# A change to a kernel

A Trainium2 kernel in raw Bass. Each change is traced through the code before it is run; then its result is given, and at the end why.

## The inputs

From the reference program:

~~~python
kernel_name = 'mk_gnn_resnorm_d1_gnn_r8_fce729'
_drawn_inputs = setup_inputs
def setup_inputs(seed: int=0):
    np.random.seed(seed)
    _w = jnp.asarray
    def _rec_inputs():
        import jax
        import jax.numpy as jnp
        _gk = jax.random.key(seed)
        x = -8.776e-05 + 1 * jax.random.normal(jax.random.fold_in(_gk, 1), (6250, 512), jnp.float32)
        _s = jax.random.randint(jax.random.fold_in(_gk, 2), (50000,), 0, 6250, jnp.int32)
        _d = jax.random.randint(jax.random.fold_in(_gk, 3), (50000,), 0, 6250, jnp.int32)
        _loop = jnp.arange(6250, dtype=jnp.int32)
        src = jnp.concatenate([_s, _d, _loop])
        dst = jnp.concatenate([_d, _s, _loop])
        _o = jnp.argsort(dst, stable=True)
        src = src[_o]
        dst = dst[_o]
        return (x, src, dst)
    x, src, dst = _rec_inputs()
    def _L0_gnn_setup():
        import jax, jax.numpy as jnp
        import numpy as np
        N_NODES = 1250
        N_EDGES = 20000
        D_IN = 512
        D_HID = 512
        D_OUT = 512
        def _gcn_norm(edge_index, n_nodes):
            loop = jnp.arange(n_nodes, dtype=edge_index.dtype)
            src = jnp.concatenate([edge_index[0], loop])
            dst = jnp.concatenate([edge_index[1], loop])
            deg = jax.ops.segment_sum(jnp.ones_like(dst, dtype=jnp.float32), dst, num_segments=n_nodes)
            dinv = jnp.where(deg > 0, jax.lax.rsqrt(jnp.maximum(deg, 1.0)), 0.0)
            norm = dinv[src] * dinv[dst]
            return (src, dst, norm)
        def _gcn_conv(x, W, b, src, dst, norm, n_nodes):
            xw = x @ W
            msg = xw[src] * norm[:, None]
            out = jax.ops.segment_sum(msg, dst, num_segments=n_nodes)
            return out + b
        key = jax.random.key(seed)
        ks = jax.random.split(key, 8)
        x = jax.random.normal(ks[0], (N_NODES, D_IN), dtype=jnp.float32)
        edge_index = jax.random.randint(ks[1], (2, N_EDGES), 0, N_NODES, dtype=jnp.int64)
        def glorot(k, fan_in, fan_out):
            s = jnp.sqrt(6.0 / (fan_in + fan_out))
            return jax.random.uniform(k, (fan_in, fan_out), dtype=jnp.float32, minval=-s, maxval=s)
        W1 = glorot(ks[2], D_IN, D_HID)
        W2 = glorot(ks[3], D_HID, D_OUT)
        W3 = glorot(ks[4], D_OUT, D_OUT)
        b1 = jnp.zeros((D_HID,), jnp.float32)
        b2 = jnp.zeros((D_OUT,), jnp.float32)
        b3 = jnp.zeros((D_OUT,), jnp.float32)
        return {'x': x, 'edge_index': edge_index, 'W1': W1, 'b1': b1, 'W2': W2, 'b2': b2, 'W3': W3, 'b3': b3}
    _L0_gnn_all = _L0_gnn_setup()
    _L0_gnn_in = {k: v for k, v in _L0_gnn_all.items() if k in ('W1', 'b1', 'W2', 'b2', 'W3', 'b3')}
    del _L0_gnn_all
    return {'x': x, 'src': src, 'dst': dst, 'L0_gnn_W1': _L0_gnn_in['W1'], 'L0_gnn_b1': _L0_gnn_in['b1'], 'L0_gnn_W2': _L0_gnn_in['W2'], 'L0_gnn_b2': _L0_gnn_in['b2'], 'L0_gnn_W3': _L0_gnn_in['W3'], 'L0_gnn_b3': _L0_gnn_in['b3']}
def setup_inputs(seed=0):
    import zlib
    import numpy as np
    out = dict(_drawn_inputs(seed))
    spreads = {'L0_gnn_b1': (0.0, 0.1), 'L0_gnn_b2': (0.0, 0.1), 'L0_gnn_b3': (0.0, 0.1)}
    factors = {}
    for name, (base, spread) in spreads.items():
        noise = np.random.default_rng([zlib.crc32(name.encode()), seed]).standard_normal(out[name].shape)
        drawn = base * np.exp(spread * noise) if base else spread * noise
        out[name] = jnp.asarray(drawn.astype(out[name].dtype))
    for name, factor in factors.items():
        out[name] = (out[name] * factor).astype(out[name].dtype)
    return out
~~~

## The kernel

This version passes the check below. Parts that the changes do not touch are left out, as marked.

~~~python
from contextlib import ExitStack
import concourse.bass as bass
from concourse import mybir
F32 = mybir.dt.float32
I32 = mybir.dt.int32
F32R = mybir.dt.float32r
BF16 = mybir.dt.bfloat16
U8 = mybir.dt.uint8
ALU = mybir.AluOpType
ACT = mybir.ActivationFunctionType
AX = mybir.AxisListType
P = 128
EPS = 1e-5
LAYERS = 3
CPQ = 4
# ... lines 16 to 18 left out
CPW = 3
CPG = CPW * CPQ
RING_QUADS = 5
# ... lines 22 to 27 stand in the diff
ASLOTS = 5
WIDE_SLOTS = 3
WINDOW = 8
# ... lines 31 to 39 left out
def gcn_three_layers_resnorm(nc, x, src, dst, W1, b1, W2, b2, W3, b3, out):
    N, D = x.shape
    E = src.shape[0]
    FB = D // P
    TILES = -(-N // P)
    LAST = N - (TILES - 1) * P
    LIST_STEPS = -(-E // (P * CPS))
    LIST_GROUPS = LIST_STEPS * CPS // LPG
    LIST_CHUNKS = LIST_STEPS * CPS
    ROW_BLOCKS = -(-LIST_CHUNKS // P)
    COLS = ROW_BLOCKS * P
# ... lines 51 to 54 left out
    X_BATCH = 4
# ... lines 56 to 58 left out
    X_BATCHES = (TILES - 1) // X_BATCH
# ... lines 60 to 65 left out
    EDGES = E - N
# ... lines 67 to 78 stand in the diff
    ALL_QUADS = len(QUAD)
    GROUP_AT = [sum(layer < l for layer, own in GROUP) for l in range(LAYERS + 1)]
    QUAD_AT = [sum(GROUP[g][0] < l for g, a in QUAD) for l in range(LAYERS + 1)]
    QUADS_TO = [sum(h <= g for h, a in QUAD) for g in range(ALL_GROUPS)]
    LAYER_QUADS = [QUAD_AT[l + 1] - QUAD_AT[l] for l in range(LAYERS)]
    DENSE_QUADS = LAYER_QUADS[1]
    BLOCKS = (TILES - 1) // BLOCK + 1
    UNITS = BLOCKS * DENSE
    WINDOWS = DENSE * P // WINDOW
    WPT = P // WINDOW
    WIN_BLOCKS = -(-WINDOWS // P)
# ... lines 90 to 97 stand in the diff
    RING = STORE_QUADS * CPQ
    LOOP_TILES = TILES - 2
# ... lines 100 to 110 left out
    UNIT_QUAD = [unit_quads(layer) for layer in range(LAYERS)]
    def load_quads(quads):
        at = [-1] * (BLOCK + 1)
# ... lines 114 to 117 left out
    LOAD_QUAD = [load_quads(quads) for quads in UNIT_QUAD]
# ... lines 119 to 124 stand in the diff
        return [k for k in range(TILES) if SPLIT_QUAD[layer][k] == q]
# ... lines 126 to 140 stand in the diff
    SHARE = -(-E // P)
# ... lines 142 to 161 left out
    assert (TILES - 1) % BLOCK == 0 and DENSE > 3 * BLOCK - 2 and YSLOTS == 2 * BLOCK and WINDOWS <= 512 and WIDTH <= 512
# ... lines 163 to 168 stand in the diff
    y_dram = [nc.dram_tensor(f"y{l}_dram", [TILES * P, D], F32, kind="Internal").ap() for l in range(LAYERS)]
    with ExitStack() as ctx:
        def sb(name, shape, dt):
            return ctx.enter_context(nc.sbuf_tensor(name, shape, dt))
        def sem(name):
            return ctx.enter_context(nc.semaphore(name))
        acc = sb("acc", [P, (TILES + 1) * D], F32)
        kept = sb("kept", [P, 2, COLS], I32)
        src_idx = kept[:, 0, :]
        lo_f = kept[:, 1, :].bitcast(F32)
        idx_stage = sb("idx_stage", [P, CPS], I32)
# ... lines 180 to 186 stand in the diff
        place_iota = sb("place_iota", [P, P], F32)
# ... lines 188 to 193 left out
        near_at = sb("near_at", [P, SHARE // NEAR], F32)
# ... lines 195 to 201 stand in the diff
        deg = sb("deg", [P, 3, TILES], F32)
        ln = sb("ln", [P, 12], F32)
# ... lines 204 to 223 stand in the diff
        x_sb = w2_sb[:, 0, :]
        turned_sb = w2_sb[:, 1, :]
# ... lines 226 to 307 left out
        y_parts = [rows.rearrange("p (c n) -> p c n", c=2)
# ... lines 309 to 314 stand in the diff
        assert len(y_rows) == len(y_parts) == YSLOTS and ASLOTS * a_words + y_words <= spare_words
        cut_extra, cut_spare = cutter(extra, extra_words), cutter(spare, spare_words)
# ... lines 317 to 319 left out
        v_hot = cut_extra(2 * 2 * WIDTH // 2).bitcast(BF16).rearrange("p (b h n) -> p b h n", b=2, h=2)
        lo_hot = cut_spare(2 * 2 * P // 2).bitcast(BF16).rearrange("p (b h n) -> p b h n", b=2, h=2)
# ... lines 322 to 330 left out
        before_win = cut_extra(P)
# ... lines 332 to 337 stand in the diff
        line_from = kept[:, :, :].rearrange("p k n -> p (k n)").bitcast(F32)
# ... lines 339 to 343 left out
        ps = ctx.enter_context(nc.psum_tensor("ps", [P, 8, 512], F32))
        ORDER_BANK, TURN_BANK, PRODUCT_BANK, DEG_BANK = 4, 4, 5, 7
        LAST_TURN_BANKS, LAST_PRODUCT_BANK = (4, 6), 2
# ... lines 347 to 354 stand in the diff
# ... lines 355 to 370 left out
        low_spread = sem("low_spread")
# ... lines 372 to 376 left out
        w_loaded = sem("w_loaded")
        x_all_loaded = sem("x_all_loaded")
        dve_done = sem("dve_done")
# ... lines 380 to 396 left out
        y0_stored = sem("y0_stored")
        groups_ready = sem("groups_ready")
# ... lines 399 to 409 left out
        added = sem("added")
        tile_staged = sem("tile_staged")
        tile_turned = sem("tile_turned")
        turn_copied = sem("turn_copied")
        tile_multiplied = sem("tile_multiplied")
        h_ready = sem("h_ready")
        y_ready = sem("y_ready")
# ... lines 417 to 429 left out
        win_values = sem("win_values")
# ... lines 431 to 434 left out
        win_kept = sem("win_kept")
        a_stored = [sem(f"a_stored{k}") for k in range(2)]
# ... lines 437 to 440 left out
# ... lines 441 to 446 stand in the diff
# ... lines 447 to 473 left out
        def units_before(layer, b):
# ... lines 475 to 480 stand in the diff
            return isinstance(v, int) and v == value
        def node_rows(dram, t, a, rows):
            return dram[bass.ds(P * t + a, rows), :]
# ... lines 484 to 487 left out
        def tile_of(t):
            return acc[:, bass.ds(D * t, D)]
        @block.sync
        def _(sp):
# ... lines 492 to 515 left out
            for t, w in ((w2_sb, W2), (w3_sb, W3)):
# ... lines 517 to 523 stand in the diff
            sp.wait_ge(tail_zeroed, 1)
            for a, rows in LAST_PARTS:
                sp.dma_start(acc[a:a + rows, (TILES - 1) * D:TILES * D], x[whole + a:whole + a + rows, :]).then_inc(x_all_loaded, 16)
# ... lines 527 to 537 left out
            def load_and_finish(t):
# ... lines 539 to 543 left out
                for a, rows in parts_of(t):
                    sp.dma_start(node_rows(out, t, a, rows), row_sb[a:a + rows, :]).then_inc(o_stored, 16)
            def tile_work(layer, t):
                if layer < LAYERS - 1:
# ... lines 548 to 553 stand in the diff
                        sp.wait_ge(win_kept, WPT * (t + 1))
                        sp.dma_start(a_dram[P * t:P * (t + 1), :], a_tiles[t % 2]).then_inc(a_stored[t % 2], 16)
# ... lines 556 to 580 left out
            def store_rows(layer, t):
# ... lines 582 to 585 left out
                else:
                    load_x(k + 1)
                    sp.wait_ge(o_ready, k + 1)
                    sp.dma_start(node_rows(out, t, 0, P), row_sb[:, :]).then_inc(o_stored, 16)
# ... lines 590 to 595 stand in the diff
                if layer == 1:
                    for k in range(2):
                        sp.wait_ge(a_stored[k], 16 * ((DENSE + 1 - k) // 2))
                    sp.wait_ge(tile_multiplied, TILES)
                for u in range(ASLOTS):
# ... lines 601 to 606 stand in the diff
# ... lines 607 to 632 left out
            with order_holds(sp):
# ... lines 634 to 640 left out
                for layer in range(LAYERS):
# ... lines 642 to 648 left out
# ... lines 649 to 654 stand in the diff
                for k in range(X_BATCHES):
# ... lines 656 to 661 left out
        def _(pool):
# ... lines 663 to 706 left out
            def gather_quad(n):
# ... lines 708 to 714 left out
                if n == 0:
                    pool.wait_ge(src_ready, 1)
                    pool.wait_ge(groups_ready, 1)
# ... lines 718 to 724 stand in the diff
# ... lines 725 to 754 left out
        def _(pe):
# ... lines 756 to 821 left out
            def weight_step(k):
# ... lines 823 to 835 left out
# ... lines 836 to 842 stand in the diff
# ... lines 843 to 847 left out
            def turn_lines():
# ... lines 849 to 858 left out
                for k in range(CPQ):
# ... lines 860 to 865 stand in the diff
# ... lines 866 to 877 left out
            def place_group(g):
# ... lines 879 to 882 left out
                if g > 0:
                    pe.wait_ge(added, 2 * g)
# ... lines 885 to 893 stand in the diff
            def turn_tile(t):
                pe.wait_ge(tile_staged, t + 1)
                if not is_static(t, 0):
                    pe.wait_ge(turn_copied, t)
# ... lines 898 to 909 stand in the diff
# ... lines 910 to 913 left out
            def turn_windows(k):
# ... lines 915 to 919 left out
# ... lines 920 to 944 stand in the diff
                bank = DENSE_BANKS[n % 2]
# ... lines 946 to 967 left out
# ... lines 968 to 986 stand in the diff
# ... lines 987 to 1036 left out
        def _(act):
# ... lines 1038 to 1064 left out
            def keep_turned(t):
                act.wait_ge(tile_turned, t + 1)
                if not is_static(t, 0):
                    act.wait_ge(tile_multiplied, t)
                act.activation(turned_sb, ps[:, TURN_BANK, :], ACT.Copy).then_inc(turn_copied, 1)
            def scale_rows(layer, t, h=h_sb, turn=None):
                act.wait_ge(h_ready, (layer * TILES + 1) + (t if turn is None else turn))
# ... lines 1072 to 1077 stand in the diff
                if not is_static(t, 0):
# ... lines 1079 to 1093 left out
            def copy_slots(g):
                rows = LAST_ROWS if own_of(g) == GROUPS - 1 else P
                act.wait_ge(summed, QUADS_TO[g])
# ... lines 1097 to 1110 stand in the diff
                    act.wait_ge(y_loaded[n % YSLOTS], 16 * loads_of(n % YSLOTS, layer, tile))
                if slot_users(layer, tile) > 0:
# ... lines 1113 to 1118 stand in the diff
                act.wait_ge(a_loaded[n % ASLOTS], 16 * (n // ASLOTS + 1))
# ... lines 1120 to 1122 left out
            def dense_layer(layer):
# ... lines 1124 to 1130 left out
                for q in range(DENSE_QUADS):
# ... lines 1132 to 1141 left out
                    for t in finished_at(layer, q):
                        if layer == LAYERS - 1:
                            std(TURN_OF[layer][t])
                        else:
                            scale_rows(layer, t, h_sb, TURN_OF[layer][t])
# ... lines 1147 to 1161 stand in the diff
                for k in range(2):
# ... lines 1163 to 1194 left out
        def _(dve):
            count = [0]
            def link(ins):
                count[0] += 1
                ins.then_inc(dve_done, 1)
                dve.wait_ge(dve_done, count[0])
            def mark(ins):
                count[0] += 1
                ins.then_inc(dve_done, 1)
            def caught_up():
                dve.wait_ge(dve_done, count[0])
# ... lines 1206 to 1280 left out
            def check_rest():
# ... lines 1282 to 1289 left out
                mark(dve.tensor_scalar(broken[:, 2:3], broken[:, 2:3], -float(P - 1), None, ALU.add))
# ... lines 1291 to 1299 stand in the diff
                caught_up()
# ... lines 1301 to 1339 left out
            def keep_lines():
# ... lines 1341 to 1348 left out
                dve.tensor_scalar(src_idx[:, 0:CHUNKS], line_vals, (1 << SRC_BITS) - 1, None, ALU.bitwise_and).then_inc(src_ready, 1)
# ... lines 1350 to 1355 stand in the diff
                firsts = ps[:, GROUP_BANK, 0:CHUNKS // CPW]
# ... lines 1357 to 1367 left out
                mark(dve.tensor_copy(slot_place[:, :], slot_i))
# ... lines 1369 to 1374 stand in the diff
                dve.wait_ge(sqrt_done, 1)
# ... lines 1376 to 1403 left out
            def add_group(g, units=0):
# ... lines 1405 to 1409 left out
                if units > 0:
                    dve.wait_ge(dense_added, units)
                own = own_of(g)
# ... lines 1413 to 1425 stand in the diff
            def norm_rows(t, last=None, turn=None):
# ... lines 1427 to 1438 left out
                dve.tensor_tensor(row, row, ps[:, X_BANK, :] if last is None else last_x[last], ALU.add).then_inc(ln_step, 1)
# ... lines 1440 to 1446 stand in the diff
                dve.tensor_scalar(ln[:, 8:9], ln[:, 7:8], EPS, None, ALU.add).then_inc(ln_step, 1)
# ... lines 1448 to 1490 left out
            def value_windows():
# ... lines 1492 to 1511 left out
                dve.tensor_tensor(v_win, v_win, keep_win, ALU.mult).then_inc(win_values, 1)
            def keep_columns(k):
# ... lines 1514 to 1520 stand in the diff
                if w >= 2:
                    dve.wait_ge(win_built, w - 1)
                for h in range(2):
                    at = h * WINDOWS + w
                    dve.tensor_scalar(lo_hot[:, w % 2, h, :], v_iota[:, HALF:HALF + P], lo_cols[:, at:at + 1], None, ALU.is_equal)
# ... lines 1526 to 1539 stand in the diff
                n = TILES * (layer - 1) + tile
# ... lines 1541 to 1546 stand in the diff
                dve.wait_ge(added, 2 * groups)
# ... lines 1548 to 1579 left out
# ... lines 1580 to 1591 stand in the diff
# ... lines 1592 to 1662 left out
def kernel(**inputs):
# ... lines 1664 to 1670 stand in the diff
        arrays[f"in_{name}_dram"] = a
        aps.append(nc.dram_tensor(f"in_{name}_dram", a.shape, mybir.dt.from_np(a.dtype), kind="ExternalInput").ap())
# ... lines 1673 to 1676 left out
~~~

## The check

Each version is built for the chip and then run in the instruction-level simulator with its race detector on. The run must end, and the outputs must be finite and agree with the reference within bounds. A version can fail by a data race, a semaphore race, a deadlock, NaN or inf, wrong values, a read of memory that it has not written, or a refusal by the build. The simulator fills memory that was never written with NaN and refuses most reads of bytes that still belong to an earlier tile.

## Change 1, to the kernel above

~~~diff
--- before.py
+++ after.py
@@ -22,6 +22,12 @@
 STORE_QUADS = 7
 DENSE = 17
 DENSE_SPARE = 700
+EARLY_DENSE = 6
+PAIR = 2
+Y0_SLOTS = 4
+A0_SLOTS = 4
+WIDE0_SLOTS = 2
+BOUNDARY = 3
 FIRST_SOURCE = 16
 BLOCK = 4
 YSLOTS = 8
@@ -67,12 +73,15 @@
     USED = -(-EDGES // P)
     GROUPS = -(-USED // CPG)
     CHUNKS = GROUPS * CPG
-    DENSE_GROUPS = (P * (EDGES // N) * DENSE - DENSE_SPARE) // (P * CPG)
+    def dense_groups(tiles):
+        return (P * (EDGES // N) * tiles - DENSE_SPARE) // (P * CPG)
+    DENSE_GROUPS, EARLY_GROUPS = dense_groups(DENSE), dense_groups(EARLY_DENSE)
     DENSE_EDGES = DENSE_GROUPS * CPG * P
     DENSE_CHUNKS = DENSE_GROUPS * CPG + DENSE
+    EARLY_CHUNKS = EARLY_GROUPS * CPG + EARLY_DENSE
     def quad_chunks(own, a):
         return [c for c in range(own * CPG + a, (own + 1) * CPG, CPW) if c < USED]
-    FIRST = [0, DENSE_GROUPS, DENSE_GROUPS]
+    FIRST = [EARLY_GROUPS, DENSE_GROUPS, DENSE_GROUPS]
     GROUP = [(layer, own) for layer in range(LAYERS) for own in range(FIRST[layer], GROUPS)]
     QUAD = [(g, a) for g, (layer, own) in enumerate(GROUP) for a in range(CPW) if quad_chunks(own, a)]
     ALL_GROUPS = len(GROUP)
@@ -90,8 +99,15 @@
     WIDTH = TILES * WINDOW
     HALF = WIDTH // 2
     TILES_UP = 1 << (TILES - 1).bit_length()
-    WIN_AT = 22
-    WIN_QUADS = LAYER_QUADS[0] - WIN_AT - 4
+    WIN_AT = 11
+    WIN_PACE = 3
+    EARLY_WINDOWS = EARLY_DENSE * WPT
+    REST_AT = WIN_AT + EARLY_WINDOWS // WIN_PACE + 1
+    REST_QUADS = LAYER_QUADS[0] - REST_AT - 6
+    PAIRS0 = (TILES + PAIR - 1) // PAIR
+    UNITS0 = PAIRS0 * EARLY_DENSE
+    UNITS0_FROM = REST_AT + 5
+    UNITS0_TO = LAYER_QUADS[0] - 6 - 3 * EARLY_DENSE
     UNITS_FROM = 2
     UNITS_TO = [0, DENSE_QUADS - 6, DENSE_QUADS - 24]
     LAST_TO = DENSE_QUADS - 3
@@ -119,6 +135,15 @@
     SPLIT_QUAD = [[-1, 0, 0, 1, 1] + [q + 2 for q in quads[BLOCK + 1:]] for quads in LOAD_QUAD]
     BLOCK_OF = [b for b in range(BLOCKS) for _ in block_of(b)]
     LAST_GROUP = [min(GROUPS - 1, (P * (EDGES // N) * (t + 1) + SPARE - 1) // (P * CPG)) for t in range(TILES)]
+    def pair_of(b):
+        return range(PAIR * b, min(PAIR * b + PAIR, TILES))
+    UNIT0_QUAD = [UNITS0_FROM + (UNITS0_TO - UNITS0_FROM) * u // UNITS0 for u in range(UNITS0)]
+    LOAD0_QUAD = [UNITS0_FROM - 4 if b < 2 else UNIT0_QUAD[(b - 1) * EARLY_DENSE - 1] + 1 for b in range(PAIRS0)]
+    SPLIT0_QUAD = [UNITS0_FROM - 2 if b < 2 else LOAD0_QUAD[b] + 1 for b in range(PAIRS0)]
+    def units0_at(q):
+        return [u for u in range(UNITS0) if UNIT0_QUAD[u] == q]
+    def splits0_at(q):
+        return [k for k in range(TILES) if SPLIT0_QUAD[k // PAIR] == q]
     def units_at(layer, q):
         return [u for u in range(UNITS) if UNIT_QUAD[layer][u] == q]
     def splits_at(layer, q):
@@ -126,15 +151,24 @@
     def first_quad(layer, own):
         return QUAD.index((GROUP.index((layer, own)), 0)) - QUAD_AT[layer]
     def finish_quads(layer):
-        dense = DENSE if layer > 0 else 0
-        sparse = [(first_quad(layer, LAST_GROUP[t] + 1) + (2 if layer == 0 else 0), 0, t) for t in range(dense, LOOP_TILES)]
-        return sorted(sparse + [(UNIT_QUAD[layer][UNITS - DENSE + t] + 1, 1, t) for t in range(dense)])
+        if layer > 0:
+            sparse = [(first_quad(layer, LAST_GROUP[t] + 1), 0, t) for t in range(DENSE, LOOP_TILES)]
+            return sorted(sparse + [(UNIT_QUAD[layer][UNITS - DENSE + t] + 1, 1, t) for t in range(DENSE)])
+        ready = sorted([(first_quad(0, LAST_GROUP[t] + 1) + 2, 0, t) for t in range(EARLY_DENSE, LOOP_TILES)]
+                       + [(UNIT0_QUAD[UNITS0 - EARLY_DENSE + t] + 3, 1, t) for t in range(EARLY_DENSE)])
+        found, at = [], -2
+        for q, late, t in ready:
+            at = max(q, at + 2)
+            found.append((at, late, t))
+        return sorted(found)
     FINISH = [finish_quads(layer) for layer in range(LAYERS)]
     TURN_OF = [{t: k for k, (q, late, t) in enumerate(finish)} for finish in FINISH]
     def finished_at(layer, q):
         return [t for at, late, t in FINISH[layer] if at == q]
     def window_quad(w):
-        return WIN_AT + WIN_QUADS * w // WINDOWS
+        if w < EARLY_WINDOWS:
+            return WIN_AT + w // WIN_PACE
+        return REST_AT + REST_QUADS * (w - EARLY_WINDOWS) // (WINDOWS - EARLY_WINDOWS)
     def windows_at(q):
         return [w for w in range(WINDOWS) if window_quad(w) == q]
     LINE_CONSTS = 6
@@ -163,6 +197,9 @@
     assert all(sorted(t for q, late, t in finish) == list(range(LOOP_TILES)) for finish in FINISH)
     assert all(LAST_GROUP[t] + 1 < GROUPS for t in range(LOOP_TILES)) and window_quad(WINDOWS - 1) < LAYER_QUADS[0] - 1
     assert all(q < LAYER_QUADS[layer] for layer in range(LAYERS) for q, late, t in FINISH[layer]) and EARLY[0] >= DENSE
+    assert all(abs(a[0] - b[0]) > 1 for a, b in zip(FINISH[0], FINISH[0][1:])) and len(pair_of(0)) == PAIR and Y0_SLOTS == 2 * PAIR
+    assert all(len(windows_at(q)) <= WIDE0_SLOTS for q in UNIT0_QUAD) and REST_AT + 2 < UNITS0_FROM and (TILES - 1) % PAIR == 0
+    assert 0 < EARLY_GROUPS and (EARLY_GROUPS + BOUNDARY) * CPG >= EARLY_DENSE * (EDGES // N + 1) + BOUNDARY * CPW
     assert FAR > 0 and (P - 2) * SHARE + SHARE + PAIR_REACH <= E and LAST_SHARE < LINE
     lines_dram = nc.dram_tensor("lines_dram", [P * LINE, 1], I32, kind="Internal").ap()
     a_dram = nc.dram_tensor("a_dram", [DENSE * P, TILES * P], U8, kind="Internal").ap()
@@ -180,7 +217,8 @@
         mask = sb("mask", [P, 2, GROUPS], F32)
         own_slot = sb("own_slot", [P, 1], F32)
         group_tile = sb("group_tile", [1, GROUPS], I32)
-        row_sb = sb("row_sb", [P, D], F32)
+        mask0 = sb("mask0", [P, 2, BOUNDARY], F32)
+        first_tiles = sb("first_tiles", [1, BOUNDARY], F32)
         h_sb = sb("h_sb", [P, D], F32)
         ident = sb("ident", [P, P], F32)
         ones = sb("ones", [P, P], F32)
@@ -195,7 +233,7 @@
         share = sb("share", [P, 4], F32)
         line_idx = sb("line_idx", [P, LINE_BLOCKS, PAIRS], I32)
         tile_first = sb("tile_first", [P, TILES], F32)
-        broken = sb("broken", [P, 12], F32)
+        broken = sb("broken", [P, 13], F32)
         unordered = sb("unordered", [1, 1], I32)
         dinv = sb("dinv", [P, TILES], F32)
         dinv_sum = sb("dinv_sum", [P, TILES], F32)
@@ -204,20 +242,24 @@
         with ExitStack() as shared:
             def first(name, shape, dt):
                 return shared.enter_context(nc.sbuf_tensor(name, shape, dt))
+            row_sb = first("row_sb", [P, D], F32)
+            y0_words = first("y0_words", [P, 4, D], F32)
             onehot = first("onehot", [P, STORE_QUADS, CPQ, P], F32)
             ring = first("ring", [P, RING, D], F32)
             w2_sb = first("w2_sb", [P, FB, D], F32)
             w123 = first("w123", [P, FB, D], F32)
             bias = first("bias", [P, LAYERS, D], F32)
         y_words = 2 * D
+        wide0 = sb("wide0", [P, WIDE0_SLOTS, PAIR * P], F32R)
+        y0_rows = sb("y0_rows", [P, 4, D], F32R)
         sb("below_dense", [P, STORE_QUADS * CPQ * P - y_words], F32)
         dense_last = sb("dense_last", [P, y_words], F32R)
         sb("ring_rows", [P, RING_QUADS * CPQ, D], F32)
         dense_first = sb("dense_first", [P, (RING - RING_QUADS * CPQ) * D], F32R)
-        sb("x_rows", [P, D], F32)
+        x_rows = sb("x_rows", [P, D], F32R)
         wide_a = sb("wide_a", [P, WIDE_SLOTS, D], F32R)
         dense_next = sb("dense_next", [P, 3 * y_words], F32R)
-        sb("above_dense", [P, D], F32)
+        above_dense = sb("above_dense", [P, D], F32R)
         assert RING - RING_QUADS * CPQ == 2 * (YSLOTS - 4) and WIDE_SLOTS == FB - 1
         wT, w23, w1_sb = (ring[:, CPS + k * FB:CPS + (k + 1) * FB, :] for k in range(3))
         w3_sb = w123
@@ -309,6 +351,11 @@
                    for rows in [dense_first[:, k * y_words:(k + 1) * y_words] for k in range(4)]
                    + [dense_next[:, k * y_words:(k + 1) * y_words] for k in range(3)] + [dense_last[:, :]]]
         a_slots = [spare[:, k * a_words:(k + 1) * a_words].bitcast(U8) for k in range(ASLOTS)]
+        y0_high = [y0_rows[:, 0, :], y0_rows[:, 2, :], x_rows[:, :], above_dense[:, :]]
+        y0_low = [y0_rows[:, 1, :], y0_rows[:, 3, :], wide_a[:, 1, :], wide_a[:, 2, :]]
+        y0_raw = [y0_words[:, 1, :], y0_words[:, 3, :], w2_sb[:, 2, :], w2_sb[:, 3, :]]
+        a0_slots = [src_idx[:, CHUNKS:CHUNKS + PAIR * P // 4].bitcast(U8)]
+        assert CHUNKS + PAIR * P // 4 <= COLS
         free_rows = y_rows[(TILES * (LAYERS - 1) - 1 - BLOCK) % YSLOTS]
         last_x = [free_rows[:, 0, :], bias[:, 2, :]]
         last_row = [row_sb, free_rows[:, 1, :]]
@@ -332,6 +379,9 @@
         win_sums = cut_spare(2 * DENSE)
         own_tile, own_node, win_first, win_limit = (cut_spare(WIN_BLOCKS) for _ in range(4))
         win_idx = cut_spare(WIN_BLOCKS).bitcast(I32)
+        a0_slots += [before_win[:, k * PAIR * P // 4:(k + 1) * PAIR * P // 4].bitcast(U8) for k in range(2)]
+        a0_slots += [cut_spare(PAIR * P // 4).bitcast(U8)]
+        assert len(a0_slots) == A0_SLOTS and len(y0_low) == Y0_SLOTS and WIDE0_SLOTS * PAIR * P == D
         spare_rows = w1_sb.rearrange("p k n -> p (k n)")
         moving, sign = (spare_rows[:, k * LINE:(k + 1) * LINE].bitcast(I32) for k in range(2))
         owner = spare_rows[:, 0:LINE_BLOCKS * P * PAIRS]
@@ -347,8 +397,9 @@
         LIST_BANK, OWNER_BANK, HIGH_BANK = 2, 7, 0
         X_BANK, BIAS_BANK, IOTA_BANK = 4, 5, 7
         GROUP_BANK, PLACE_BANK = 4, 2
-        SLOT_AT = 3 * P
-        BUILD_BANK, BUILD_BANKS, DENSE_BANKS = 6, (6, 3), (3, 6)
+        SLOT_AT, FIRST_AT = 3 * P, 3 * P
+        BUILD_BANK, DENSE_BANKS = 5, (3, 6)
+        TURN_BANKS = (BUILD_BANK, 6)
         iota_ps = ps[:, IOTA_BANK, 2 * P:3 * P]
         turned = ps[:, :, :].rearrange("p b n -> p (b n)")
         consts_ready = sem("consts_ready")
@@ -441,6 +492,17 @@
         split_ready = sem("split_ready")
         dense_done = sem("dense_done")
         dense_added = sem("dense_added")
+        b3_loaded = sem("b3_loaded")
+        first_ready = sem("first_ready")
+        first_spread = sem("first_spread")
+        mask0_ready = sem("mask0_ready")
+        a0_loaded = [sem(f"a0_loaded{k}") for k in range(A0_SLOTS)]
+        a0_ready = sem("a0_ready")
+        y0_loaded = [sem(f"y0_loaded{k}") for k in range(Y0_SLOTS)]
+        high0_ready = sem("high0_ready")
+        split0_ready = sem("split0_ready")
+        dense0_done = sem("dense0_done")
+        dense0_added = sem("dense0_added")
         any_places = sem("any_places")
         any_counted = sem("any_counted")
         any_staged = sem("any_staged")
@@ -475,6 +537,8 @@
             return (layer - 1) * UNITS + b * DENSE
         def slot_users(layer, tile):
             return units_before(layer, BLOCK_OF[tile - YSLOTS] + 1) if tile >= YSLOTS else units_before(layer, 0)
+        def units0_before(k):
+            return max(0, k // PAIR - 1) * EARLY_DENSE
         def landed(n):
             return 16 * sum(len(chunks_of(m)) for m in range(n % RING_QUADS, n + 1, RING_QUADS) if not closes_layer(m))
         def is_static(v, value):
@@ -517,7 +581,6 @@
                 sp.dma_start(t[:, :, :], w.rearrange("(k p) n -> p k n", p=P)).then_inc(w_loaded, 16)
             for l, b in enumerate((b1, b2)):
                 sp.dma_start(b_row[0:1, l, :], b.rearrange("(a d) -> a d", a=1)).then_inc(w_loaded, 16)
-            sp.dma_start(bias[:, 2, :], b3.rearrange("(a d) -> a d", a=1).broadcast_to([P, D])).then_inc(w_loaded, 16)
             whole = (TILES - 1) * P
             sp.dma_start(acc[:, 0:(TILES - 1) * D].rearrange("p (t d) -> p t d", d=D),
                          x[0:whole, :].rearrange("(t p) d -> p t d", p=P)).then_inc(x_all_loaded, 16)
@@ -548,6 +611,36 @@
                     store(layer, t)
                 else:
                     load_and_finish(t)
+            def load_b3():
+                sp.dma_start(bias[:, 2, :], b3.rearrange("(a d) -> a d", a=1).broadcast_to([P, D])).then_inc(b3_loaded, 16)
+            def load_y0(k):
+                if k == 0:
+                    sp.wait_ge(y0_stored, 16 * (X_BATCHES + 1))
+                    sp.wait_ge(win_values, 1)
+                if units0_before(k) > 0:
+                    sp.wait_ge(dense0_done, units0_before(k))
+                sp.dma_start(y0_raw[k % Y0_SLOTS], node_rows(y_dram[0], k, 0, P)).then_inc(y0_loaded[k % Y0_SLOTS], 16)
+            def load_a0(u):
+                b, t = divmod(u, EARLY_DENSE)
+                if u == 0:
+                    for k in range(2):
+                        sp.wait_ge(a_stored[k], 16 * ((EARLY_DENSE + 1 - k) // 2))
+                if u >= A0_SLOTS:
+                    sp.wait_ge(a0_ready, u - A0_SLOTS + 1)
+                width = P * len(pair_of(b))
+                sp.dma_start(a0_slots[u % A0_SLOTS][:, 0:width],
+                             a_dram[P * t:P * (t + 1), P * PAIR * b:P * PAIR * b + width]).then_inc(a0_loaded[u % A0_SLOTS], 16)
+            def load_dense0(q):
+                for b in range(PAIRS0):
+                    if LOAD0_QUAD[b] == q:
+                        for k in pair_of(b):
+                            load_y0(k)
+                if q == UNITS0_FROM - 2:
+                    for u in range(A0_SLOTS):
+                        load_a0(u)
+                for u in range(A0_SLOTS, UNITS0):
+                    if UNIT0_QUAD[u - A0_SLOTS] == q:
+                        load_a0(u)
             def store_a(q):
                 for t in range(DENSE):
                     if window_quad(WPT * t + WPT - 1) + 1 == q:
@@ -590,6 +683,7 @@
             def first_layer():
                 for q in range(LAYER_QUADS[0]):
                     store_a(q)
+                    load_dense0(q)
                     for t in finished_at(0, q):
                         store_rows(0, t)
             def start_dense(layer):
@@ -601,6 +695,8 @@
                     load_a(layer, u)
                 if layer == 1:
                     sp.wait_ge(bias_spread, 1)
+                    sp.wait_ge(dense0_done, UNITS0)
+                    load_b3()
                 sp.wait_ge(y_early, 16 * BLOCK * layer)
                 for k in range(1, BLOCK + 1):
                     load_y(layer, k)
@@ -649,6 +745,7 @@
                     if layer == 0:
                         start_dense(layer + 1)
             with sp.Else():
+                load_b3()
                 load_w1()
                 sp.wait_ge(src_padded, 1)
                 load_list(any_src, src, src_loaded)
@@ -718,7 +815,7 @@
                 if n == QUADS:
                     pool.wait_ge(w_copied, W_STEPS)
                     window_consts()
-                if n == WIN_AT - 8:
+                if n == WIN_AT - 1:
                     gather_windows()
                 if n >= RING_QUADS:
                     pool.wait_ge(summed, n - RING_QUADS + 1)
@@ -836,7 +933,7 @@
                 else:
                     i = k - 3 * FB - 4
                     product(lambda j: wT[:, j, i * P:(i + 1) * P], w23, 3 * FB + 4)
-            pe.wait_ge(w_loaded, 16 * 5)
+            pe.wait_ge(w_loaded, 16 * 4)
             for k in range(FB):
                 weight_step(k)
             with pe.Fori(0, COUNTS // 2) as m:
@@ -860,6 +957,9 @@
                     mm = pe.matmul(ps[k * WIDE:(k + 1) * WIDE, IOTA_BANK, SLOT_AT:SLOT_AT + GROUPS], ones[0:1, 0:WIDE],
                                    lo_f[0:1, k * CPW:CHUNKS:CPG], start=True, stop=True, tile_position=(0, k * WIDE))
                 mm.then_inc(slots_ready, 1)
+                pe.wait_ge(first_ready, 1)
+                pe.matmul(ps[:, GROUP_BANK, FIRST_AT:FIRST_AT + BOUNDARY], ones[0:1, :], first_tiles[0:1, :],
+                          start=True, stop=True).then_inc(first_spread, 1)
             def sum_quad(n):
                 r, (g, a) = n % RING_QUADS, QUAD[n]
                 layer = layer_of(g)
@@ -885,9 +985,15 @@
                 pe.matmul(ps[:, PLACE_BANK, :], place_hot[0:rows, g % 2, :], slots[0:rows, g % 2, :],
                           start=True, stop=True).then_inc(placed, 1)
             def turn_done_tile(t):
-                pe.wait_ge(added, 2 * (LAST_GROUP[t] + 1))
-                if t > 0:
-                    pe.wait_ge(turn_copied, t)
+                turn = TURN_OF[0][t]
+                if t < EARLY_DENSE:
+                    pe.wait_ge(dense0_added, UNITS0 - EARLY_DENSE + t + 1)
+                    pe.wait_ge(added, 2 * BOUNDARY)
+                else:
+                    pe.wait_ge(added, 2 * (GROUP.index((0, LAST_GROUP[t])) + 1))
+                if turn > 0:
+                    pe.wait_ge(turn_copied, turn)
+                    pe.wait_ge(h_ready, turn)
                 for k in range(FB):
                     mm = pe.transpose(ps[:, TURN_BANK, k * P:(k + 1) * P], acc[:, D * t + k * P:D * t + (k + 1) * P], ident[:, :])
                 mm.then_inc(tile_turned, 1)
@@ -898,12 +1004,12 @@
                 for k in range(FB):
                     mm = pe.transpose(ps[:, TURN_BANK, k * P:(k + 1) * P], row_sb[:, k * P:(k + 1) * P], ident[:, :])
                 mm.then_inc(tile_turned, 1)
-            def multiply_tile(t):
+            def multiply_tile(t, bank=PRODUCT_BANK):
                 pe.wait_ge(turn_copied, t + 1)
                 if not is_static(t, 0):
                     pe.wait_ge(h_ready, t)
                 for k in range(FB):
-                    mm = pe.matmul(ps[:, PRODUCT_BANK, :], turned_sb[:, k * P:(k + 1) * P], w123[:, k, :],
+                    mm = pe.matmul(ps[:, bank, :], turned_sb[:, k * P:(k + 1) * P], w123[:, k, :],
                                    start=(k == 0), stop=(k == FB - 1))
                 mm.then_inc(tile_multiplied, 1)
             def sum_starts():
@@ -920,25 +1026,37 @@
                 for h in range(2):
                     for b in range(WIN_BLOCKS):
                         width = min(P, WINDOWS - P * b)
-                        mm = pe.transpose(ps[:, BUILD_BANKS[h], P * b:P * b + width],
+                        mm = pe.transpose(ps[:, TURN_BANKS[h], P * b:P * b + width],
                                           rows[0:width, b, h * P:(h + 1) * P], ident[0:width, 0:width])
                 mm.then_inc(win_turned, 1)
             def build_window(w):
                 pe.wait_ge(win_hot, w + 1)
-                if w > 1:
-                    pe.wait_ge(win_kept, w - 1)
+                if w > 0:
+                    pe.wait_ge(win_kept, w)
                 for h in range(2):
-                    mm = pe.matmul(ps[:, BUILD_BANKS[w % 2], 0:WIDTH], lo_hot[:, w % 2, h, :], v_hot[:, w % 2, h, :], start=(h == 0), stop=(h == 1))
+                    mm = pe.matmul(ps[:, BUILD_BANK, 0:WIDTH], lo_hot[:, w % 2, h, :], v_hot[:, w % 2, h, :], start=(h == 0), stop=(h == 1))
                 mm.then_inc(win_built, 1)
             def build(q):
-                if q == 7:
+                if q == 3:
                     sum_starts()
-                if q == WIN_AT - 4:
+                if q == WIN_AT - 2:
                     turn_windows(0)
-                if q == WIN_AT - 3:
+                if q == WIN_AT - 1:
                     turn_windows(1)
-                for w in windows_at(q):
-                    build_window(w)
+            def dense0_unit(u):
+                b, t = divmod(u, EARLY_DENSE)
+                bank = DENSE_BANKS[u % 2]
+                tiles = pair_of(b)
+                if t == 0:
+                    pe.wait_ge(split0_ready, tiles[-1] + 1)
+                pe.wait_ge(a0_ready, u + 1)
+                if u >= 2:
+                    pe.wait_ge(dense0_added, u - 1)
+                for k, tile in enumerate(tiles):
+                    for part in (y0_high, y0_low):
+                        mm = pe.matmul(ps[:, bank, :], wide0[:, u % WIDE0_SLOTS, P * k:P * (k + 1)], part[tile % Y0_SLOTS],
+                                       start=(k == 0 and part is y0_high), stop=(k == len(tiles) - 1 and part is y0_low))
+                mm.then_inc(dense0_done, 1)
             def dense_unit(layer, u):
                 b, t = divmod(u, DENSE)
                 n = units_before(layer, 0) + u
@@ -968,19 +1086,30 @@
             def first_layer():
                 for q in range(LAYER_QUADS[0]):
                     g, a = QUAD[q]
+                    windows, units = windows_at(q), units0_at(q)
+                    for w in windows[:1]:
+                        build_window(w)
                     sum_quad(q)
+                    for w in windows[1:2]:
+                        build_window(w)
                     if a == 0 and q > 0:
                         place_group(g - 1)
                     for t in finished_at(0, q + 1):
                         turn_done_tile(t)
                     for t in finished_at(0, q):
-                        multiply_tile(t)
+                        multiply_tile(TURN_OF[0][t], TURN_BANK)
                     build(q)
+                    for w in windows[2:]:
+                        build_window(w)
+                    for u in units:
+                        dense0_unit(u)
             def last_tiles(layer):
                 place_group(GROUP_AT[layer + 1] - 1)
                 if layer > 0:
                     return
                 pe.wait_ge(added, 2 * GROUP_AT[1])
+                pe.wait_ge(dense0_added, UNITS0)
+                pe.wait_ge(h_ready, LOOP_TILES)
                 for j in range(2):
                     rows = tile_of(LOOP_TILES + j)
                     for k in range(FB):
@@ -1072,6 +1201,8 @@
                 act.activation(tile_of(t), h[:, :], ACT.Copy, scale=dinv[:, bass.ds(t, 1)]).then_inc(y_ready, 1)
             def spread_bias(layer):
                 if layer > 0:
+                    if layer == LAYERS - 1:
+                        act.wait_ge(b3_loaded, 16)
                     act.copy(ps[:, BIAS_BANK, :], bias[:, layer, :]).then_inc(bias_spread, 1)
             def spread_x(t):
                 act.wait_ge(x_loaded, parts_done(TILES) if is_static(t, TILES - 1) else 16 * t + 16)
@@ -1097,14 +1228,14 @@
                 if g >= 2:
                     act.wait_ge(placed, g - 1)
                 act.copy(slots[0:rows, g % 2, :], ps[0:rows, g % BANKS, :]).then_inc(slots_copied, 1)
-            def keep_windows(q):
-                for w in windows_at(q):
+            def keep_windows(windows):
+                for w in windows:
                     t, k = divmod(w, WPT)
                     act.wait_ge(win_built, w + 1)
                     if k == 0 and t > 1:
                         act.wait_ge(a_stored[t % 2], 16 * (t // 2))
                     act.copy(a_tiles[t % 2].rearrange("p (s n) -> p s n", n=P)[:, :, WINDOW * k:WINDOW * (k + 1)],
-                             ps[:, BUILD_BANKS[w % 2], 0:WIDTH].rearrange("p (s n) -> p s n", n=WINDOW)).then_inc(win_kept, 1)
+                             ps[:, BUILD_BANK, 0:WIDTH].rearrange("p (s n) -> p s n", n=WINDOW)).then_inc(win_kept, 1)
             def high_part(layer, tile):
                 n = TILES * (layer - 1) + tile
                 if tile > 0:
@@ -1113,6 +1244,17 @@
                     act.wait_ge(dense_done, slot_users(layer, tile))
                 act.copy(y_parts[n % YSLOTS][:, 0, :],
                          y_rows[n % YSLOTS][:, 1, :] if tile > 0 else tile_of(source(0))).then_inc(high_ready, 1)
+            def high0(k):
+                act.wait_ge(y0_loaded[k % Y0_SLOTS], 16 * (k // Y0_SLOTS + 1))
+                if units0_before(k) > 0:
+                    act.wait_ge(dense0_done, units0_before(k))
+                act.copy(y0_high[k % Y0_SLOTS], y0_raw[k % Y0_SLOTS]).then_inc(high0_ready, 1)
+            def widen_a0(u):
+                width = P * len(pair_of(u // EARLY_DENSE))
+                act.wait_ge(a0_loaded[u % A0_SLOTS], 16 * (u // A0_SLOTS + 1))
+                if u >= WIDE0_SLOTS:
+                    act.wait_ge(dense0_done, u - WIDE0_SLOTS + 1)
+                act.copy(wide0[:, u % WIDE0_SLOTS, 0:width], a0_slots[u % A0_SLOTS][:, 0:width]).then_inc(a0_ready, 1)
             def widen_a(layer, u):
                 n = units_before(layer, 0) + u
                 width = P * len(block_of(u // DENSE))
@@ -1147,15 +1289,22 @@
             def first_layer():
                 for q in range(LAYER_QUADS[0]):
                     g = QUAD[q][0]
+                    windows = windows_at(q)
+                    for k in splits0_at(q):
+                        high0(k)
+                    keep_windows(windows[:1])
                     if q + 1 == QUADS_TO[g]:
                         copy_slots(g)
                     for t in finished_at(0, q + 1):
-                        keep_turned(t)
-                    keep_windows(q)
+                        keep_turned(TURN_OF[0][t])
+                    keep_windows(windows[1:])
+                    for u in units0_at(q + 1):
+                        widen_a0(u)
                     for t in finished_at(0, q):
-                        scale_rows(0, t)
+                        scale_rows(0, t, h_sb, TURN_OF[0][t])
             def last_tiles(layer):
                 if layer == 0:
+                    act.wait_ge(dense0_done, UNITS0)
                     for k in range(2):
                         act.wait_ge(tile_turned, LOOP_TILES + k + 1)
                         act.activation(last_turned[k], ps[:, LAST_TURN_BANKS[k], :], ACT.Copy).then_inc(turn_copied, 1)
@@ -1291,9 +1440,12 @@
                 mark(dve.tensor_scalar(broken[:, 6:7], broken[:, 10:11], -float(WIDE - 1), None, ALU.add))
                 mark(dve.tensor_scalar(broken[:, 8:9], broken[:, 8:9], -1.0, float(WINDOW), ALU.mult, ALU.add))
                 mark(dve.tensor_scalar(broken[:, 7:8], used[:, DENSE_CHUNKS - 1:DENSE_CHUNKS], -float(P * DENSE - 1), None, ALU.add))
+                mark(dve.tensor_scalar(broken[:, 12:13], used[:, EARLY_CHUNKS - 1:EARLY_CHUNKS], -float(P * EARLY_DENSE - 1), None, ALU.add))
                 mark(dve.tensor_scalar(broken[:, 3:4], broken[:, 3:4], -float(MOST_ENDS), None, ALU.add))
                 mark(dve.tensor_scalar(broken[:, 4:5], broken[:, 4:5], -float(MOST_NEAR), None, ALU.add))
-                link(dve.tensor_tensor(broken[:, 5:6], broken[:, 5:6], share[:, 0:1], ALU.mult))
+                mark(dve.tensor_tensor(broken[:, 5:6], broken[:, 5:6], share[:, 0:1], ALU.mult))
+                caught_up()
+                link(dve.tensor_tensor(broken[:, 7:8], broken[:, 7:8], broken[:, 12:13], ALU.max))
                 link(dve.tensor_reduce(broken[:, 11:12], broken[:, 0:9], AX.X, ALU.max))
                 dve.tensor_scalar(broken[:, 9:10], broken[:, 11:12], 0.0, None, ALU.is_gt).then_inc(order_checked, 1)
             def pick_moving(k):
@@ -1350,6 +1502,8 @@
                 dve.wait_ge(src_ready, 1)
                 link(dve.tensor_scalar(line_vals, line_vals, SRC_BITS, None, ALU.arith_shift_right))
                 dve.tensor_copy(lo_f[:, 0:CHUNKS], line_vals).then_inc(low_ready, 1)
+                at = HIGH_BANK * 512 + EARLY_GROUPS * CPG
+                dve.tensor_copy(first_tiles[:, :], turned[0:1, at:at + (BOUNDARY - 1) * CPG + 1:CPG]).then_inc(first_ready, 1)
                 link(dve.tensor_copy(group_tile[:, :], turned[0:1, HIGH_BANK * 512:HIGH_BANK * 512 + CHUNKS:CPG]))
             def keep_groups():
                 dve.wait_ge(low_spread, 1)
@@ -1369,6 +1523,12 @@
                 dve.tensor_scalar(mask[:, 1, :], lows, own_place[:, 0:1], 0.5, ALU.is_gt, ALU.mult).then_inc(groups_ready, 1)
                 caught_up()
                 dve.wait_ge(groups_ready, 1)
+                dve.wait_ge(first_spread, 1)
+                for part in range(2):
+                    dve.scalar_tensor_tensor(out=mask0[:, part, :], in0=ps[:, GROUP_BANK, FIRST_AT:FIRST_AT + BOUNDARY],
+                                             scalar=float(EARLY_DENSE - part), in1=mask[:, part, EARLY_GROUPS:EARLY_GROUPS + BOUNDARY],
+                                             op0=ALU.is_ge, op1=ALU.mult).then_inc(mask0_ready, 1)
+                dve.wait_ge(mask0_ready, 2)
             def invert_degrees(twice):
                 d, root, t1 = deg[:, 0, :], deg[:, 1, :], deg[:, 2, :]
                 dve.tensor_scalar(d, ps[:, DEG_BANK, 0:TILES], 1.0, None, ALU.add).then_inc(deg_ready, 1)
@@ -1413,13 +1573,15 @@
                 t = dve.value_load(group_tile[0:1, own:own + 1], min_val=0, max_val=TILES - 1)
                 for part in range(2):
                     rows = tile_of(t + part)
-                    dve.scalar_tensor_tensor(out=rows, in0=ps[:, PLACE_BANK, :], scalar=mask[:, part, own:own + 1],
+                    near = mask0[:, part, g:g + 1] if g < BOUNDARY else mask[:, part, own:own + 1]
+                    dve.scalar_tensor_tensor(out=rows, in0=ps[:, PLACE_BANK, :], scalar=near,
                                              in1=rows, op0=ALU.mult, op1=ALU.add).then_inc(added, 1)
             def bias_rows(layer, t, h=h_sb, bank=PRODUCT_BANK, turn=None):
+                k = t if turn is None else turn
                 if layer == 0:
-                    dve.wait_ge(tile_multiplied, t + 1)
-                if h is h_sb and not (layer == 0 and is_static(t, 0)):
-                    dve.wait_ge(y_ready, layer * TILES + (t if turn is None else turn))
+                    dve.wait_ge(tile_multiplied, k + 1)
+                if h is h_sb and not (layer == 0 and is_static(k, 0)):
+                    dve.wait_ge(y_ready, layer * TILES + k)
                 dve.scalar_tensor_tensor(out=h[:, :], in0=ps[:, bank, :] if layer == 0 else tile_of(t),
                                          scalar=dinv_sum[:, bass.ds(t, 1)], in1=bias[:, 0, :] if layer == 0 else ps[:, BIAS_BANK, :],
                                          op0=ALU.mult, op1=ALU.add).then_inc(h_ready, 1)
@@ -1440,7 +1602,7 @@
                 dve.wait_ge(ln_step, done + 2)
                 dve.bn_stats(ln[:, 0:6], row).then_inc(ln_step, 1)
                 stats_done = dve.to_reg(done + 3)
-                dve.wait_ge(w_loaded, 16 * 5)
+                dve.wait_ge(w_loaded, 16 * 4)
                 dve.wait_ge(ln_step, stats_done)
                 dve.bn_aggr(ln[:, 6:8], ln[:, 0:6]).then_inc(ln_step, 1)
                 dve.wait_ge(ln_step, done + 4)
@@ -1514,7 +1676,7 @@
                 dve.wait_ge(win_turned, k + 1)
                 columns = (v_cols, lo_cols)[k]
                 for h in range(2):
-                    dve.tensor_scalar(columns[:, h * WINDOWS:(h + 1) * WINDOWS], ps[:, BUILD_BANKS[h], 0:WINDOWS],
+                    dve.tensor_scalar(columns[:, h * WINDOWS:(h + 1) * WINDOWS], ps[:, TURN_BANKS[h], 0:WINDOWS],
                                       (-float(HALF + 1), 0.0)[k], None, ALU.add).then_inc(win_columns, 1)
                 dve.wait_ge(win_columns, 2 * (k + 1))
             def stage_window(w):
@@ -1526,14 +1688,14 @@
                     one = dve.tensor_scalar(v_hot[:, w % 2, h, :], v_iota, v_cols[:, at:at + 1], None, ALU.is_equal)
                 one.then_inc(win_hot, 1)
             def build(q):
-                if q == 5:
+                if q == 2:
                     window_masks()
-                if q == 8:
+                if q == 4:
                     find_windows()
-                if q == WIN_AT - 5:
+                if q == WIN_AT - 3:
                     value_windows()
-                if q in (WIN_AT - 4, WIN_AT - 3):
-                    keep_columns(q - (WIN_AT - 4))
+                if q in (WIN_AT - 2, WIN_AT - 1):
+                    keep_columns(q - (WIN_AT - 2))
                 for w in windows_at(q + 1):
                     stage_window(w)
             def low_part(layer, tile):
@@ -1541,6 +1703,19 @@
                 dve.wait_ge(high_ready, n + 1)
                 dve.tensor_tensor(y_parts[n % YSLOTS][:, 1, :], y_rows[n % YSLOTS][:, 1, :] if tile > 0 else tile_of(source(0)),
                                   y_parts[n % YSLOTS][:, 0, :].bitcast(F32), ALU.subtract).then_inc(split_ready, 1)
+            def low0(k):
+                dve.wait_ge(high0_ready, k + 1)
+                dve.tensor_tensor(y0_low[k % Y0_SLOTS], y0_raw[k % Y0_SLOTS], y0_high[k % Y0_SLOTS].bitcast(F32),
+                                  ALU.subtract).then_inc(split0_ready, 1)
+            def add0_unit(u, groups):
+                dve.wait_ge(dense0_done, u + 1)
+                if groups > 0:
+                    dve.wait_ge(added, 2 * groups)
+                if u > 0:
+                    dve.wait_ge(dense0_added, u)
+                rows = tile_of(u % EARLY_DENSE)
+                dve.scalar_tensor_tensor(out=rows, in0=ps[:, DENSE_BANKS[u % 2], :], scalar=0.5, in1=rows,
+                                         op0=ALU.mult, op1=ALU.add).then_inc(dense0_added, 1)
             def add_unit(layer, u, groups):
                 n = units_before(layer, 0) + u
                 dve.wait_ge(dense_done, n + 1)
@@ -1580,12 +1755,16 @@
             def first_layer():
                 for q in range(LAYER_QUADS[0]):
                     g, a = QUAD[q]
+                    for u in units0_at(q - 1):
+                        add0_unit(u, g - (1 if a == 0 else 0))
                     finish_quad(q)
                     if a == 0 and q > 0:
                         add_group(g - 1)
                     build(q)
                     for t in finished_at(0, q):
-                        bias_rows(0, t)
+                        bias_rows(0, t, h_sb, TURN_BANK, TURN_OF[0][t])
+                    for k in splits0_at(q):
+                        low0(k)
             def last_tiles(layer):
                 add_group(GROUP_AT[layer + 1] - 1, units_before(layer, BLOCKS) if layer > 0 else 0)
                 dve.wait_ge(added, 2 * GROUP_AT[layer + 1])
@@ -1664,7 +1843,7 @@
     import concourse.bacc as bacc
     import numpy as np
     from concourse.bass_utils import run_bass_kernel_spmd
-    nc = bacc.Bacc("TRN2", target_bir_lowering=False, num_devices=1)
+    nc = bacc.Bacc("TRN2", target_bir_lowering=False, num_devices=1, dynamic_dma_scratch_size=8192)
     arrays, aps = {}, []
     for name in _INS:
         a = np.ascontiguousarray(inputs[name])
~~~

### Trace

1. Inventory, in diff order.
 - Constants: early dense tiles, pair size, slot counts, quad schedules for layer 0, and `FINISH[0]` spaced by 2.
 - `broken` grows to 13 columns; `mask0` and `first_tiles` are new.
 - `row_sb` moves into the shared region with `y0_words`. Their aliases are `wide0` and `y0_rows`; `x_rows` and `above_dense` become F32R.
 - `a0_slots` lie in `src_idx`, `before_win` and `spare`.
 - Banks: `BUILD_BANK` 5, `TURN_BANKS` (5, 6), `FIRST_AT` in bank 4, layer-0 product in bank 4.
 - Semaphores: b3, first, mask0, a0, y0, high0, split0 and dense0.
 - SP: b3 moves later, new y0 and a0 loads. Pool: `gather_windows` at n=10.
 - PE: `first_spread`, `dense0_unit`, reordered windows. ACT: `high0`, `widen_a0`. DVE: `mask0`, `low0`, `add0_unit`.
 - Build: `dynamic_dma_scratch_size=8192`.

2. Numbers. TILES=49, USED=782, GROUPS=66, DENSE_GROUPS=22, EARLY_GROUPS=11588//1536=7, EARLY_CHUNKS=90. Layer 0 holds groups 7..65; the last has two quads, so LAYER_QUADS[0]=176. REST_AT=44, REST_QUADS=126, PAIRS0=25, UNITS0=150, units run from quad 49 to 151. The boundary assert is 120 >= 111, and it holds.

3. Do the finishes fit? With SPARE near 700 (its line is left out), ready quads near the end are 149, 150, 151, 152, 152, 152, 153, 154, 155, 161, 164, 167, 173. Spacing by two gives 149, 151, ..., 173, below 176. Closed for that SPARE.

4. Layout in words. `row_sb` 512 lies under `wide0` 2·256; `y0_words` 2048 under `y0_rows` 2048. Then 3584 = 2560+1024, ring 14336 = 10240+4096, `w2_sb` 2048 = `x_rows` 512 + `wide_a` 1536, and `w123` plus `bias` 3584 = `dense_next` 3072 + `above_dense` 512. So `y0_raw[2]`, which is `w2_sb[:, 2, :]`, is the same bytes as `y0_low[2]`; slots 0, 1 and 3 match likewise. `above_dense` is `bias[:, 2, :]`, which explains the late b3.
 Growth is 8192 bytes of `y0_words` plus a few dozen bytes, against 8192 returned by the scratch. The full sum has left-out terms.

5. Is b3 ordered? `sp.wait_ge(dense0_done, UNITS0)` precedes `load_b3()` in `start_dense`, so the last PE read of `y0_high[3]` is past. `spread_bias(2)` waits `b3_loaded` 16. `w_loaded` now has W2, W3, b1, b2, which is four, and the printed waits say `16 * 4`. Closed.

6. Could y0 loads overwrite W2 while PE reads it? `load_y0(0)` waits `win_values`. DVE's `find_windows` and `value_windows` follow PE's `sum_starts` at q=3, which follows the weight steps. The Trainium skill's TensorE page says matmuls complete in program order. The DVE wait on the starts is in left-out lines, but its data dependency requires it. For k=4, `units0_before` is 6, so pair 0 is done before its slots are reused; `high0` repeats the wait.

7. a0 slots. At q=47 SP waits both `a_stored` for 48; tiles 0 to 5 give three stores each, and tile 6 is stored near quad 55. Slot 0 ends at 792+64=856 words, inside 896 columns. `before_win` is past its use after `win_values`. Reuse waits `a0_ready` u−3, and `wide0` reuse waits `dense0_done` u−1.

8. Window deadlock? Quad 12 has w=3,4,5. DVE at q=11 stages 5 after `win_built` 4, which needs PE to build w=3 at the start of q=12. That needs `win_kept` 3, ACT's last keep at q=11. ACT may first wait for `copy_slots` and `keep_turned`; PE issues both before `windows[2:]`. `build_window(w)` waits `win_kept` w, so bank 5 is exclusive. Last windows fall near quad 169 at most two per quad. No cycle.

9. Dense units. Up to two per quad. Unit u waits `dense0_added` u−1; DVE adds quad q−1's units at the start of q. ACT widens quad q+1's units at the end of q, waiting for units PE issues by q. For pair 24, split quad = last unit of pair 22 plus 2, before its first unit. Banks 3 and 6 alternate with the wait on adds. No cycle.

10. Product in bank 4. `multiply_tile` waits `turn_copied`, so ACT has read the transpose; the next `turn_done_tile` waits `h_ready` for the prior turn, so DVE has read the product. Finishes two quads apart keep turn q+1 after product q−1. For the last tiles PE waits `dense0_added` 150 and `h_ready` 47, freeing banks 6 and 4. Closed.

11. Boundary masks. Part 0 keeps groups whose first tile is at least 6, part 1 at least 5; by group 10, edge 15360 lies near node 960, past 768. `add0_unit` waits `added` for the groups issued before it. Values agree; the 0.5 cannot be compared with `add_unit`, whose scalar is left out.

12. `first_spread` writes `ps[:, GROUP_BANK, FIRST_AT:FIRST_AT + BOUNDARY]`, bank 4 columns 384..386. DVE's `firsts` is bank 4 columns 0..263. Bytes are disjoint, but the Trainium skill's PSUM page says a TensorE write and a VectorE read in one bank and quadrant collide even at disjoint columns. What orders them? PE's only wait there is `first_ready`, which DVE raises in `keep_lines`, before `keep_groups` waits `low_spread` and reads `firsts`. `slots_ready` goes from PE to DVE, not back. `groups_ready` is raised afterwards, and PE is shown no wait on it before this matmul.

13. Could the reading be finished anyway? PE runs four small matmuls into bank 7, then this one, while DVE begins its chain over `firsts`. The `mask[:, 1, :]` and `mask0` lines run after the slot copy. Which of DVE's reads are of PSUM stands in left-out lines, as do PE's waits before the slots. On the printed lines nothing holds PE until DVE has left bank 4. Before the change the slot rows went to bank 7, not this one.

14. Weighing. Aliases, pacing, turns and b3 close. The SBUF total and the halved scratch stay uncertain. The one place with no printed closing wait is the bank-4 matmul beside DVE's reads of `firsts`. It comes before layer 0, thus first. The forecast is an unordered PSUM bank access, with real chance of a pass if a left-out wait covers it.

Verdict before the run: it fails with a data race (chance of passing: 48 in 100).

### Result

The version failed with a data race.

~~~text
PsumBankConflict: PSUM bank conflict (core 0): DVE READ(ps) and the earlier PE WRITE(ps) both use PSUM bank 4, partitions 0-31, and nothing orders them: the earlier instruction is PE instruction #958 and engine DVE is only synchronized with PE instructions through #953.
Prior Instruction I-8573 :  PE Matmult wait:S[first_ready]>=1 out=[dt.float32@ps_set+2432:[[4096, 128], [1, 3]]] in=[dt.float32@first_tiles_set:[[3, 1], [1, 3]], dt.float32@ones_set:[[128, 1], [1, 128]]] start_tensor_calc=True stop_tensor_calc=True tile_size=(32, 128) tile_position=(0, 0)  update:S[first_spread]++1
Current Instruction I-23728 : DVE TensorTensor wait:S[low_spread]>=1 out=[dt.int32@ring_set+2688:[[14336, 128], [1, 792]]] in=[dt.float32@kept_set+896:[[1792, 128], [1, 792]], dt.float32@ps_set+2048:[[4096, 128], [1, 264], [0, 3]]] op=AluOpType.subtract  update:S[dve_done]++1
~~~

## Trying a fix

Step 12 found this. PE #958 is the `first_spread` matmul: offset 2432 is bank 4, column 384. DVE's subtract reads `firsts` from 2048, gated only by `low_spread` (through #953). The repair waits for `first_spread` before that read; keeping the bank, the existing wait moves up.

~~~diff
--- before.py
+++ after.py
@@ -1508,4 +1508,5 @@
             def keep_groups():
                 dve.wait_ge(low_spread, 1)
+                dve.wait_ge(first_spread, 1)
                 firsts = ps[:, GROUP_BANK, 0:CHUNKS // CPW]
                 lows = ps[:, GROUP_BANK, 0:CHUNKS // CPW:CPQ]
@@ -1524,5 +1525,4 @@
                 caught_up()
                 dve.wait_ge(groups_ready, 1)
-                dve.wait_ge(first_spread, 1)
                 for part in range(2):
                     dve.scalar_tensor_tensor(out=mask0[:, part, :], in0=ps[:, GROUP_BANK, FIRST_AT:FIRST_AT + BOUNDARY],
~~~

DVE now reads bank 4 only after the last early PE write there, and the later mask reads stay behind the same wait. `first_ready` is raised in `keep_lines`, before the moved wait, so no cycle is printed; a left-out PE wait before the slot matmuls could make one, which is unlikely. Of matmuls, the instruction numbers leave room only for the four slot ones. Larger risks are faults hidden until now: the window banks, the aliases of `w2_sb`, and the pacing of layer 0. Chance of passing: 66 in 100.

The patched version passed the check.

The pass confirms that waiting for `first_spread` ahead of the `firsts` subtract cures the fault, and that the faults feared to be hidden do not show; the patched version was not run on a chip. Given up is DVE's overlap of that chain with PE's four slot matmuls and the added one. Issuing the added matmul before those of `low_spread` would also do. That nothing left out closes a cycle was a guess, which the pass bears out.

## Why change 1 failed

The rule is by bank and quadrant: the Trainium skill's PSUM page says that two different engines that access one bank × quadrant at the same time collide even at other columns. Before the change, the printed PE writes after `low_spread` in `turn_lines` went to `IOTA_BANK`, so DVE's wait on `low_spread` was enough for its reads of `firsts`.

The page says such a collision raises error 1004 on trn2 and readers mostly get wrong data, so a chip is exposed to harm whenever the two overlap; not run.

The trace in hindsight. Step 12 decided it, and its remark that `slots_ready` goes from PE to DVE and not back holds.

Step 13 left DVE's PSUM reads to left-out lines; the message settles one of them. Step 3 rested on an assumed SPARE, and step 6 on a left-out DVE wait. The SBUF total doubted in step 14 is settled for this build, since the patched version only moves one wait and allocates the same.

To carry over. When an added matmul puts a few columns into a PSUM bank that another engine is still reading, look for a wait that orders the write and that engine's reads, one way or the other; disjoint columns do not help within one bank and quadrant.
